# A change to a kernel

A Trainium2 kernel in raw Bass. Each change is traced through the code before it is run; then its result is given, and at the end why.

## The inputs

From the reference program:

~~~python
kernel_name = 'mk_sandwich_d1_jaxref_r4_8b3aa0'
~~~

The reference program's inputs, by name, type and shape:

~~~text
L0_attn_x: float32 [4, 1024, 256]
L0_attn_Wq: float32 [256, 256]
L0_attn_bq: float32 [256]
L0_attn_Wk: float32 [256, 256]
L0_attn_bk: float32 [256]
L0_attn_Wv: float32 [256, 256]
L0_attn_bv: float32 [256]
L0_attn_Wp: float32 [256, 256]
L0_attn_bp: float32 [256]
L0_ffn_w1_w: float32 [1024, 256]
L0_ffn_w1_s: float32 [1024]
L0_ffn_w2_w: float32 [1024, 256]
L0_ffn_w2_s: float32 [1024]
L0_ffn_h1_w: float32 [1024, 1024]
L0_ffn_h1_s: float32 [1024]
L0_ffn_h2_w: float32 [1024, 1024]
L0_ffn_h2_s: float32 [1024]
L0_ffn_w3_w: float32 [256, 1024]
L0_ffn_w3_s: float32 [256]
~~~

## The kernel

This version passes the check below. Parts that the changes do not touch are left out, as marked.

~~~python
# ... lines 1 to 4 stand in the diff
F32R = mybir.dt.float32r
BF16 = mybir.dt.bfloat16
I32 = mybir.dt.int32
ACT = mybir.ActivationFunctionType
ALU = mybir.AluOpType
AX = mybir.AxisListType
P = 128
BATCH, SEQ, DIM = 4, 1024, 256
HEADS, HEAD_DIM = 16, 16
HIDDEN = 1024
TOKENS = BATCH * SEQ
BLK = 512
BLOCKS = TOKENS // BLK
TILES = BLK // P
CT = DIM // P
HT = HIDDEN // P
QUAD = 4
QUADS = BATCH * HEADS // QUAD
ST = SEQ // P
QROWS = QUAD * HEAD_DIM
STACK = 6 * HEAD_DIM
# ... lines 26 to 31 stand in the diff
H1_AT = 2 * CT * HIDDEN
# ... lines 33 to 39 stand in the diff
        dram[name] = nc.dram_tensor(name, shape, dt, kind="Internal").ap()
        return dram[name]
    q_scr = scratch("q_scr", (3, BATCH * DIM, SEQ), BF16)
    k_scr = scratch("k_scr", (3, BATCH * DIM, SEQ), BF16)
    v_scr = scratch("v_scr", (QUADS * P, ST, P), F32)
    m_scr = scratch("m_scr", (3, BATCH * HEADS, SEQ), BF16)
# ... lines 46 to 114 stand in the diff
    k_rows = k_scr.rearrange("s (b c p) t -> s b p c t", p=P, c=CT)
    v_rows = v_scr.rearrange("(b q p) s n -> b q p s n", p=P, q=HEADS // QUAD)
    with ExitStack() as ctx:
        def sb(name, shape, dt):
            return ctx.enter_context(nc.sbuf_tensor(name, shape, dt))
        def sem(name):
            return ctx.enter_context(nc.semaphore(name))
        x_in = [sb(f"x_in{u}", [P, TILES, DIM], F32) for u in range(2)]
        x_norm = [sb(f"x_norm{u}", [P, TILES, DIM], F32) for u in range(2)]
        x_hi = [sb(f"x_hi{u}", [P, CT, BLK], F32R) for u in range(2)]
        x_lo = [sb(f"x_lo{u}", [P, CT, BLK], F32R) for u in range(2)]
# ... lines 126 to 131 stand in the diff
        std = sb("std", [P, TILES], F32)
# ... lines 133 to 138 stand in the diff
        stats_seen = sem("stats_seen")
        var_done = sem("var_done")
# ... lines 141 to 151 left out
        high_done = sem("high_done")
        rest_done = sem("rest_done")
# ... lines 154 to 159 stand in the diff
        block = ctx.enter_context(nc.Block())
        def blocks(eng, first, body):
            first(0, 0, 0)
            with eng.Fori(0, BATCH - 1) as b:
                body((b, 0, 2 * b), (b, 1, 2 * b + 1))
                body((b, 1, 2 * b + 1), (b + 1, 0, 2 * b + 2))
            b = BATCH - 1
            body((b, 0, 2 * b), (b, 1, 2 * b + 1))
            body((b, 1, 2 * b + 1), None)
        @block.sync
        def _(sp):
            def load(n, u):
# ... lines 172 to 180 stand in the diff
                    t0 = u * BLK
                    if not last:
# ... lines 183 to 190 left out
                    for q in range(HEADS // QUAD):
                        sp.dma_start(v_rows[b, q, :, TILES * u:TILES * (u + 1), :],
                                     v_aug[u][:, :, QUAD * q:QUAD * (q + 1), :]
                                     .rearrange("p t h n -> p t (h n)")).then_inc(stored[u], 16)
            first(0, 0, 0)
            with sp.Fori(0, BATCH - 1) as b:
                body(b, False)
# ... lines 198 to 204 stand in the diff
                dve.wait_ge(x_loaded[u], 16 * (b + 1))
                for t in range(TILES):
                    dve.bn_stats(stats[:, t, :], x_in[u][:, t, :]).then_inc(stats_done, 1)
                dve.wait_ge(stats_done, TILES * (n + 1))
                dve.sem_inc(stats_seen, 1)
# ... lines 210 to 222 left out
            def parts(b, u, n):
                dve.wait_ge(qk_copied, QK * (n + 1))
                dve.wait_ge(stored[u], 16 * (STORES * b + 1))
                dve.tensor_copy(part[0][u][:, :, :], qkv[:, 0:QK, :]).then_inc(high_done, 1)
                dve.wait_ge(high_done, n + 1)
                dve.wait_ge(low_done, n + 1)
                dve.tensor_tensor(rest[:, :, :], qkv[:, 0:QK, :], part[0][u][:, :, :],
# ... lines 230 to 237 stand in the diff
                    normalise(*ahead)
# ... lines 239 to 250 stand in the diff
                pool.memset(v_aug[u][:, :, :, HEAD_DIM:HEAD_DIM + 1], 1.0).then_inc(aug_set, 1)
                pool.memset(v_aug[u][:, :, :, HEAD_DIM + 1:], 0.0).then_inc(aug_set, 1)
# ... lines 253 to 258 stand in the diff
                                       ALU.subtract).then_inc(low_done, 1)
        @block.scalar
        def _(act):
            def std_of(b, u, n):
                act.wait_ge(var_done, TILES * (n + 1))
                act.activation(std[:, :], mean_var[:, :, 1], ACT.Sqrt, bias=eps[:, :]).then_inc(std_done, 1)
            def high_of_x(b, u, n):
                act.wait_ge(xT_done, n + 1)
                act.activation(x_hi[u][:, :, :], xT_ps[:, :, :], ACT.Copy).then_inc(hi_done, 1)
            def copy_qkv(b, u, n):
                act.wait_ge(rest_done, n + 1)
                for m in range(MT):
                    act.wait_ge(qkv_done, MT * n + m + 1)
                    if m == QK:
                        act.wait_ge(vT_done, n + 1)
                    act.activation(qkv[:, m, :], qkv_ps[:, m, :], ACT.Identity, bias=bias[:, m:m + 1],
                                   scale=alpha[:, m:m + 1]).then_inc(qk_copied if m < QK else v_copied, 1)
            def copy_v(b, u, n):
                act.wait_ge(vT_done, n + 2)
                act.wait_ge(stored[u], 16 * (STORES * b + 1))
# ... lines 279 to 286 stand in the diff
                copy_qkv(*now)
                copy_v(*now)
                if ahead:
                    high_of_x(*ahead)
            blocks(act, first, body)
        @block.tensor
        def _(pe):
            def turn_x(b, u, n):
                pe.wait_ge(norm_done, TILES * (n + 1))
                pe.wait_ge(lo_done, n)
                for t in range(TILES):
                    for c in range(CT):
                        i = pe.transpose(xT_ps[:, c, t * P:(t + 1) * P],
                                         x_norm[u][:, t, c * P:(c + 1) * P], ident[:, :])
                i.then_inc(xT_done, 1)
            def project_x(b, u, n):
# ... lines 303 to 308 stand in the diff
                        i = pe.matmul(qkv_ps[:, m, :], w, x_lo[u][:, c, :], start=False, stop=(c == CT - 1))
                    i.then_inc(qkv_done, 1)
            def turn_v(b, u, n):
                pe.wait_ge(qk_copied, QK * (n + 1))
                pe.wait_ge(v_copied, CT * (n + 1))
                for t in range(TILES):
                    for c in range(CT):
# ... lines 316 to 332 stand in the diff
            return ctx.enter_context(nc.sbuf_tensor(name, shape, dt))
        def sem(name):
            return ctx.enter_context(nc.semaphore(name))
        q_st = sb("q_st", [STACK, QUAD, SEQ], BF16)
        k_st = sb("k_st", [STACK, QUAD, SEQ], BF16)
        top = sb("top", [P, QUAD * ST], F32)
        neg = sb("neg", [QUAD * ST, P], F32)
        left = sb("left", [QUAD * ST, P], F32)
        left2 = sb("left2", [QUAD * ST, P], F32)
        m_part = sb("m_part", [QUAD * ST, 3, P], BF16)
        s_ps = [ctx.enter_context(nc.psum_tensor(f"s_ps{i}", [P, SEQ], F32)) for i in range(3)]
        t_ps = ctx.enter_context(nc.psum_tensor("t_ps", [QUAD * ST, P], F32))
        loaded = sem("mx_loaded")
        scored = sem("mx_scored")
        reduced = sem("mx_reduced")
        turned = sem("mx_turned")
        stepped = sem("mx_stepped")
        stored = sem("mx_stored")
        block = ctx.enter_context(nc.Block())
# ... lines 352 to 367 stand in the diff
                act.sem_inc(s, 1)
# ... lines 369 to 411 stand in the diff
        def sem(name):
            return ctx.enter_context(nc.semaphore(name))
        q_st = [sb(f"q_st{u}", [STACK_M, QUAD, SEQ], BF16) for u in range(2)]
        k_st = [sb(f"k_st{u}", [STACK_M, QUAD, SEQ], BF16) for u in range(2)]
# ... lines 416 to 418 left out
        s_ps = [ctx.enter_context(nc.psum_tensor(f"sc_ps{i}", [P, SEQ], F32)) for i in range(3)]
        y_ps = ctx.enter_context(nc.psum_tensor("y_ps", [P, SEQ], F32))
        loaded = [sem(f"loaded{u}") for u in range(2)]
        ones_set = sem("ones_set")
        scored = sem("scored")
        probs_ready = sem("probs_ready")
# ... lines 425 to 430 stand in the diff
        @block.sync
        def _(sp):
            def load(g, u):
                for i in range(6):
                    at = slice(i * HEAD_DIM, (i + 1) * HEAD_DIM)
                    for st, scr, s in ((q_st, q_scr, Q_PART[i]), (k_st, k_scr, K_PART[i])):
                        sp.dma_start(st[u][at, :, :], scr[s, bass.ds(g * QROWS, QROWS), :]
                                     .rearrange("(j d) t -> d j t", d=HEAD_DIM)).then_inc(loaded[u], 16)
                sp.dma_start(q_st[u][STACK:STACK_M, :, :],
                             m_scr[:, bass.ds(g * QUAD, QUAD), :]).then_inc(loaded[u], 16)
                sp.dma_start(v_st[u][:, :, :], v_scr[bass.ds(g * P, P), :, :]).then_inc(loaded[u], 16)
            def body(h, last):
                for u in range(2):
                    g = 2 * h + u
                    sp.wait_ge(y_copied, g + 2)
# ... lines 446 to 458 stand in the diff
            for u in range(2):
                pool.sem_inc(y_stored[u], 16)
            for u in range(2):
                pool.memset(k_st[u][STACK:STACK_M, :, :], 1.0).then_inc(ones_set, 1)
# ... lines 463 to 493 left out
        def _(act):
            act.sem_inc(pv_done, 2)
            act.sem_inc(probs_ready, 3)
            with act.Fori(0, QUADS // 2) as h:
                for u in range(2):
                    g = 2 * h + u
                    for s in range(ST):
                        act.wait_ge(pv_done, g * ST + s + 1)
                        for j in range(QUAD):
                            a = s * QUAD + j
                            act.wait_ge(scored, g * N + a + 1)
                            act.activation(probs[s % 2][j][:, :], s_ps[a % 3][:, :], ACT.Exp,
                                           scale=SCALE).then_inc(probs_ready, 1)
        @block.vector
        def _(dve):
            with dve.Fori(0, QUADS // 2) as h:
                for u in range(2):
                    g = 2 * h + u
# ... lines 512 to 518 stand in the diff
    y_heads = y_scr.rearrange("(b h d) t -> b h d t", b=BATCH, d=2 * HEAD_DIM)
    with ExitStack() as ctx:
        def sb(name, shape, dt):
            return ctx.enter_context(nc.sbuf_tensor(name, shape, dt))
        def sem(name):
            return ctx.enter_context(nc.semaphore(name))
        y = sb("y", [P, CT, BLK], F32)
        sums = sb("sums", [HEADS, BLK], F32)
        rsum = sb("rsum", [HEADS, BLK], F32)
        zn = sb("zn", [P, TILES, DIM], F32)
        x1 = [sb(f"x1_{u}", [P, TILES, DIM], F32) for u in range(2)]
# ... lines 530 to 543 left out
        BANKS = 6
# ... lines 545 to 551 stand in the diff
        y_hi_done = sem("y_hi_done")
# ... lines 553 to 584 left out
        def bank_of(t):
            return bank[t % BANKS]
# ... lines 587 to 601 left out
        block = ctx.enter_context(nc.Block())
        def blocks(eng, first, step, end):
            first()
            step(0, 0, (0, 1), None)
            with eng.Fori(0, BATCH - 1) as b:
                step(2 * b + 1, 1, (b + 1, 0), (b, 0))
                step(2 * b + 2, 0, (b + 1, 1), (b, 1))
            step(BLOCKS - 1, 1, None, (BATCH - 1, 0))
# ... lines 610 to 635 stand in the diff
        def _(pe):
# ... lines 637 to 665 left out
            def turn_out(f):
# ... lines 667 to 675 stand in the diff
                for k in range(HT):
# ... lines 677 to 687 left out
            def step(i, u, ahead, behind):
# ... lines 689 to 711 left out
                wide(i, L3_AT, H2_AT, HIDDEN, (6, 7), h_hi[1], h_lo[1], None)
# ... lines 713 to 719 stand in the diff
                act.wait_ge(ln_var_done, TILES * (n + 1))
                act.activation(std[:, :], mean_var[:, :, 1], ACT.Sqrt, bias=eps[:, :]).then_inc(ln_std_done, 1)
# ... lines 722 to 790 left out
        def _(dve):
# ... lines 792 to 798 left out
            def ln_norm(n, dst, src, done):
# ... lines 800 to 802 left out
                for a in range(TILES):
# ... lines 804 to 810 stand in the diff
                dve.wait_ge(spread_done, t + 1)
                dve.tensor_tensor(y[:, :, :], side[:, :, :], y[:, :, :], ALU.mult).then_inc(y_done, 1)
                dve.wait_ge(y_hi_done, t + 1)
# ... lines 814 to 820 stand in the diff
                if not isinstance(t, int) or t >= 2:
# ... lines 822 to 827 stand in the diff
                ln_norm(ln_x1(t), zn, x1[u], x1n_done)
            def low_of_x1(t):
                dve.wait_ge(x2_hi_done, t + 1)
                dve.tensor_tensor(x2_lo[:, :, :], side[:, :, :], x2_hi[:, :, :].bitcast(F32),
                                  ALU.subtract).then_inc(x2_lo_done, 1)
# ... lines 833 to 835 left out
            def out_sum(f, u):
                ln_norm(ln_out(f), o_sb, side_t, o_norm)
                dve.wait_ge(o_norm, TILES * (f + 1))
                dve.tensor_tensor(o_sb[:, :, :], o_sb[:, :, :], x1[u][:, :, :], ALU.add).then_inc(o_done, 1)
# ... lines 840 to 846 stand in the diff
                if layer == 0:
# ... lines 848 to 856 left out
            def step(i, u, ahead, behind):
                t = i + 1
                for n in range(HT):
# ... lines 860 to 862 left out
                    dve.scalar_tensor_tensor(hid[n % 3][:, :], bank_of(2 * n + 1)[:, :],
                                             scales[:, S2_AT + n:S2_AT + n + 1], gate[n % 3][:, :],
# ... lines 865 to 877 stand in the diff
                        high_of_hidden(i, layer, n)
                        if n:
                            low_of_hidden(i, layer, n - 1)
                        if n == 6 and layer == 2 and ahead:
# ... lines 882 to 888 stand in the diff
                out_sum(BLOCKS - 1, (BLOCKS - 1) % 2)
            blocks(dve, first, step, end)
# ... lines 891 to 899 left out
    attn_b = [np.asarray(a) for a in (L0_attn_bq, L0_attn_bk, L0_attn_bv, L0_attn_bp)]
    ffn = [np.asarray(a) for a in (L0_ffn_w1_w, L0_ffn_w2_w, L0_ffn_h1_w, L0_ffn_h2_w, L0_ffn_w3_w)]
    ffn_s = [np.asarray(a) for a in (L0_ffn_w1_s, L0_ffn_w2_s, L0_ffn_h1_s, L0_ffn_h2_s, L0_ffn_w3_s)]
# ... lines 903 to 918 left out
~~~

## The check

Each version is built for the chip and then run in the instruction-level simulator with its race detector on. The run must end, and the outputs must be finite and agree with the reference within bounds. A version can fail by a data race, a semaphore race, a deadlock, NaN or inf, wrong values, a read of memory that it has not written, or a refusal by the build. The simulator fills memory that was never written with NaN and refuses most reads of bytes that still belong to an earlier tile. The race detector takes semaphore waits and drains, with what follows from them, as order. Queue order serves between TensorE's matmuls and transposes, except in the row-tile case below; on another engine it does not order a compute instruction's write after an earlier compute instruction's read, whatever the distance. It also counts as data races, when nothing orders them, two engines on one PSUM bank and 32-partition quadrant, reads included; two matmuls from different row tiles of one tiling mode into one bank and quadrant; and two Pool instructions in which different Q7 cores both read or both write the same 16 partitions, the cores being counted from each operand's start partition. A wait on an engine's compute instruction covers its earlier compute instructions. Most reads of SBUF or PSUM bytes last written under another tensor's name are refused, padding included.

## Change 1, to the kernel above

~~~diff
--- before.py
+++ after.py
@@ -1,4 +1,5 @@
 from contextlib import ExitStack
+from dataclasses import dataclass
 import concourse.bass as bass
 from concourse import mybir
 F32 = mybir.dt.float32
@@ -26,6 +27,9 @@
 STACK_M = STACK + 3
 EPS = 1e-5
 SCALE = HEAD_DIM ** -0.5
+NORMS_LIMIT = (40 / SCALE) ** 2
+NORMS_MARGIN = 1.05
+LOW_BITS = 0xFFF
 Q_PART = [0, 0, 1, 1, 0, 2]
 K_PART = [0, 1, 0, 1, 2, 0]
 W1_AT, W2_AT = 0, CT * HIDDEN
@@ -33,7 +37,20 @@
 H2_AT = H1_AT + HT * HIDDEN
 W3_AT = H2_AT + HT * HIDDEN
 W_ALL = W3_AT + HT * DIM
+W_CHUNK = W_ALL // QUADS
 S1_AT, S2_AT, SH1_AT, SH2_AT, S3_AT, S_ALL = 0, HT, 2 * HT, 3 * HT, 4 * HT, 4 * HT + CT
+@dataclass
+class Constants:
+    signs: object
+    alpha: object
+    bias: object
+    scales: object
+    ident: object
+    spread: object
+    gather: object
+    eps: object
+    top_norms: object
+    wide_range: object
 def layer(nc, x, attn_w, attn_wT, attn_b, ffn_w, ffn_s, out):
     dram = {}
     def scratch(name, shape, dt):
@@ -46,69 +63,30 @@
     y_scr = scratch("y_scr", (QUADS * P, SEQ), F32)
     w_scr = scratch("w_scr", (P, W_ALL), F32)
     with ExitStack() as keep:
-        def sb(name, shape, dt, stack=keep):
-            return stack.enter_context(nc.sbuf_tensor(name, shape, dt))
-        def sem(name, stack=keep):
-            return stack.enter_context(nc.semaphore(name))
+        def sb(name, shape, dt):
+            return keep.enter_context(nc.sbuf_tensor(name, shape, dt))
+        c = Constants(
+            signs=sb("signs", [P, 4, CT, DIM], F32R),
+            alpha=sb("alpha", [P, 4 * CT], F32),
+            bias=sb("bias", [P, 4 * CT], F32),
+            scales=sb("scales", [P, S_ALL], F32),
+            ident=sb("ident", [P, P], F32),
+            spread=sb("spread", [HEADS, CT, P], F32),
+            gather=sb("gather", [P, 2 * CT, 2 * HEADS], BF16),
+            eps=sb("eps", [P, 1], F32),
+            top_norms=sb("top_norms", [2 * HEADS, BLOCKS], F32),
+            wide_range=sb("wide_range", [1, 1], I32),
+        )
+        project(nc, x, attn_w, attn_wT, attn_b, ffn_s, c, q_scr, k_scr, v_scr)
+        bound_scores(nc, c, m_scr)
+        row_maxima(nc, c, q_scr, k_scr, m_scr)
         W = sb("W", [P, W_ALL], F32R)
-        signs = sb("signs", [P, 4, CT, DIM], F32R)
-        alpha = sb("alpha", [P, 4 * CT], F32)
-        bias = sb("bias", [P, 4 * CT], F32)
-        scales = sb("scales", [P, S_ALL], F32)
-        ident = sb("ident", [P, P], F32)
-        spread = sb("spread", [HEADS, CT, P], F32)
-        eps = sb("eps", [P, 1], F32)
-        w_in_scr = sem("w_in_scr")
-        w_loaded = sem("w_loaded")
-        setup(nc, attn_w, attn_wT, attn_b, ffn_w, ffn_s, w_scr, W, signs, alpha, bias, scales,
-              ident, spread, eps, w_in_scr)
-        project(nc, x, signs, alpha, bias, ident, eps, q_scr, k_scr, v_scr, w_scr, W, w_in_scr, w_loaded)
-        row_maxima(nc, q_scr, k_scr, m_scr, ident)
-        attention(nc, q_scr, k_scr, v_scr, m_scr, y_scr)
-        tail_ffn(nc, x, y_scr, W, signs, alpha, bias, scales, ident, spread, eps, out, w_loaded)
-def setup(nc, attn_w, attn_wT, attn_b, ffn_w, ffn_s, w_scr, W, signs, alpha, bias, scales,
-          ident, spread, eps, w_in_scr):
-    with (nc.sbuf_tensor("w_nat", [P, 4 * CT, DIM], F32) as w_nat,
-          nc.sbuf_tensor("w_tr", [P, 4, CT, DIM], F32) as w_tr,
-          nc.sbuf_tensor("abs_sum", [P, 4 * CT], F32) as abs_sum,
-          nc.semaphore("nat_loaded") as nat_loaded, nc.semaphore("tr_loaded") as tr_loaded,
-          nc.semaphore("small_loaded") as small_loaded, nc.semaphore("filled") as filled,
-          nc.semaphore("summed") as summed, nc.Block() as block):
-        @block.sync
-        def _(sp):
-            sp.dma_start(w_tr[:, :, :, :], attn_wT).then_inc(tr_loaded, 16)
-            sp.dma_start(w_nat[:, :, :], attn_w).then_inc(nat_loaded, 16)
-            sp.dma_start(bias[:, :], attn_b).then_inc(small_loaded, 16)
-            sp.dma_start(scales[:, :], ffn_s).then_inc(small_loaded, 16)
-            sp.dma_start(w_scr, ffn_w).then_inc(w_in_scr, 16)
-            sp.wait_ge(small_loaded, 32)
-        @block.scalar
-        def _(act):
-            act.wait_ge(tr_loaded, 16)
-            act.activation(signs[:, :, :, :], w_tr[:, :, :, :], ACT.Sign)
-        @block.vector
-        def _(dve):
-            dve.memset(eps[:, :], EPS)
-            dve.wait_ge(nat_loaded, 16)
-            dve.tensor_reduce(abs_sum[:, :], w_nat[:, :, :], AX.X, ALU.add,
-                              apply_absolute_value=True).then_inc(summed, 1)
-            dve.wait_ge(summed, 1)
-            dve.tensor_scalar(alpha[:, :], abs_sum[:, :], 1.0 / DIM, None, ALU.mult)
-        @block.gpsimd
-        def _(pool):
-            pool.memset(ident[:, :], 0.0).then_inc(filled, 1)
-            pool.memset(spread[:, :, :], 1.0).then_inc(filled, 1)
-            pool.wait_ge(filled, 2)
-            pool.affine_select(out=ident[:, :], in_=ident[:, :], compare_op=ALU.not_equal, fill=1.0,
-                               base=0, pattern=[[-1, P]], channel_multiplier=1)
-            pool.affine_select(out=spread[:, :, :], in_=spread[:, :, :], compare_op=ALU.is_ge, fill=0.0,
-                               base=0, pattern=[[P, CT], [1, P]],
-                               channel_multiplier=-HEAD_DIM).then_inc(filled, 1)
-            pool.wait_ge(filled, 3)
-            pool.affine_select(out=spread[:, :, :], in_=spread[:, :, :], compare_op=ALU.is_ge, fill=0.0,
-                               base=HEAD_DIM - 1, pattern=[[-P, CT], [-1, P]],
-                               channel_multiplier=HEAD_DIM)
-def project(nc, x, signs, alpha, bias, ident, eps, q_scr, k_scr, v_scr, w_scr, W, w_in_scr, w_loaded):
+        w_bits = sb("w_bits", [P, QUADS], F32)
+        attention(nc, q_scr, k_scr, v_scr, m_scr, y_scr, ffn_w, w_scr, W, w_bits)
+        tail_ffn(nc, x, y_scr, c, W, w_bits, out)
+def project(nc, x, attn_w, attn_wT, attn_b, ffn_s, const, q_scr, k_scr, v_scr):
+    signs, alpha, bias, ident, eps, gather = (const.signs, const.alpha, const.bias, const.ident, const.eps,
+                                              const.gather)
     QK = 2 * CT
     x_blk = x.rearrange("b (h t p) c -> (b h) p t c", p=P, t=TILES)
     q_rows = q_scr.rearrange("s (b c p) t -> s b p c t", p=P, c=CT)
@@ -126,6 +104,10 @@
         qkv = sb("qkv", [P, 3 * CT, BLK], F32)
         rest = sb("rest", [P, QK, BLK], F32)
         part = [[sb(f"part{s}{u}", [P, QK, BLK], BF16) for u in range(2)] for s in range(3)]
+        square = sb("square", [P, QK, BLK], BF16)
+        w_nat = sb("w_nat", [P, 4 * CT, DIM], F32)
+        w_tr = sb("w_tr", [P, 4, CT, DIM], F32)
+        abs_sum = sb("abs_sum", [P, 4 * CT], F32)
         v_aug = [sb(f"v_aug{u}", [P, TILES, HEADS, 2 * HEAD_DIM], F32) for u in range(2)]
         stats = sb("stats", [P, TILES, 6], F32)
         mean_var = sb("mean_var", [P, TILES, 2], F32)
@@ -133,6 +115,7 @@
         rstd = sb("rstd", [P, TILES], F32)
         xT_ps = ctx.enter_context(nc.psum_tensor("xT_ps", [P, CT, BLK], F32))
         qkv_ps = ctx.enter_context(nc.psum_tensor("qkv_ps", [P, 3 * CT, BLK], F32))
+        norm_ps = qkv_ps[0:2 * HEADS, 2, :]
         vT_ps = qkv_ps[:, 0:2, :].rearrange("p a (t c) -> p (a t) c", c=DIM)
         x_loaded = [sem(f"x_loaded{u}") for u in range(2)]
         stats_done = sem("stats_done")
@@ -154,6 +137,17 @@
         mid_done = sem("mid_done")
         low_done = sem("low_done")
         aug_set = sem("aug_set")
+        square_done = sem("square_done")
+        norms_done = sem("norms_done")
+        norms_read = sem("norms_read")
+        tr_loaded = sem("tr_loaded")
+        nat_loaded = sem("nat_loaded")
+        small_loaded = sem("small_loaded")
+        signs_done = sem("signs_done")
+        summed = sem("summed")
+        alpha_done = sem("alpha_done")
+        eps_set = sem("eps_set")
+        filled = sem("filled")
         stored = [sem(f"stored{u}") for u in range(2)]
         STORES = 3 * 2 + HEADS // QUAD
         MT = 3 * CT
@@ -172,9 +166,11 @@
                 sp.dma_start(x_in[u][:, :, :], x_blk[n]).then_inc(x_loaded[u], 16)
             def first(b, u, n):
                 load(0, 0)
+                sp.dma_start(w_tr[:, :, :, :], attn_wT).then_inc(tr_loaded, 16)
+                sp.dma_start(w_nat[:, :, :], attn_w).then_inc(nat_loaded, 16)
+                sp.dma_start(bias[:, :], attn_b).then_inc(small_loaded, 16)
                 load(1, 1)
-                sp.wait_ge(w_in_scr, 16)
-                sp.dma_start(W[:, :].bitcast(F32), w_scr).then_inc(w_loaded, 16)
+                sp.dma_start(const.scales[:, :], ffn_s).then_inc(small_loaded, 16)
             def body(b, last):
                 for u in range(2):
                     n = 2 * b + u
@@ -198,7 +194,6 @@
             body(BATCH - 1, True)
             for u in range(2):
                 sp.wait_ge(stored[u], 16 * (STORES * BATCH + 1))
-            sp.wait_ge(w_loaded, 16)
         @block.vector
         def _(dve):
             def normalise(b, u, n):
@@ -230,8 +225,18 @@
                                   ALU.subtract).then_inc(rest_done, 1)
                 dve.wait_ge(rest_done, n + 2)
                 dve.tensor_copy(part[1][u][:, :, :], rest[:, :, :]).then_inc(mid_done, 1)
+            def top_norm(b, u, n):
+                dve.wait_ge(norms_done, n + 2)
+                dve.tensor_reduce(const.top_norms[:, bass.ds(n, 1)], norm_ps, AX.X, ALU.max)\
+                    .then_inc(norms_read, 1)
             def first(b, u, n):
+                dve.memset(eps[:, :], EPS).then_inc(eps_set, 1)
                 normalise(b, u, n)
+                dve.wait_ge(nat_loaded, 16)
+                dve.tensor_reduce(abs_sum[:, :], w_nat[:, :, :], AX.X, ALU.add,
+                                  apply_absolute_value=True).then_inc(summed, 1)
+                dve.wait_ge(summed, 1)
+                dve.tensor_scalar(alpha[:, :], abs_sum[:, :], 1.0 / DIM, None, ALU.mult).then_inc(alpha_done, 1)
                 low_of_x(b, u, n)
             def body(now, ahead):
                 if ahead:
@@ -239,12 +244,33 @@
                 parts(*now)
                 if ahead:
                     low_of_x(*ahead)
+                top_norm(*now)
             blocks(dve, first, body)
         @block.gpsimd
         def _(pool):
+            pool.memset(ident[:, :], 0.0).then_inc(filled, 1)
+            pool.memset(const.spread[:, :, :], 1.0).then_inc(filled, 1)
+            pool.memset(gather[:, :, :], 1.0).then_inc(filled, 1)
+            pool.wait_ge(filled, 3)
+            pool.affine_select(out=ident[:, :], in_=ident[:, :], compare_op=ALU.not_equal, fill=1.0,
+                               base=0, pattern=[[-1, P]], channel_multiplier=1).then_inc(filled, 1)
+            pool.affine_select(out=const.spread[:, :, :], in_=const.spread[:, :, :], compare_op=ALU.is_ge,
+                               fill=0.0, base=0, pattern=[[P, CT], [1, P]],
+                               channel_multiplier=-HEAD_DIM).then_inc(filled, 1)
+            pool.affine_select(out=gather[:, :, :], in_=gather[:, :, :], compare_op=ALU.is_ge, fill=0.0,
+                               base=0, pattern=[[P, QK], [-HEAD_DIM, 2 * HEADS]],
+                               channel_multiplier=1).then_inc(filled, 1)
+            pool.wait_ge(filled, 6)
+            pool.affine_select(out=const.spread[:, :, :], in_=const.spread[:, :, :], compare_op=ALU.is_ge,
+                               fill=0.0, base=HEAD_DIM - 1, pattern=[[-P, CT], [-1, P]],
+                               channel_multiplier=HEAD_DIM).then_inc(filled, 1)
+            pool.affine_select(out=gather[:, :, :], in_=gather[:, :, :], compare_op=ALU.is_ge, fill=0.0,
+                               base=HEAD_DIM - 1, pattern=[[-P, QK], [HEAD_DIM, 2 * HEADS]],
+                               channel_multiplier=-1).then_inc(filled, 1)
             pool.sem_inc(low_done, 1)
             pool.sem_inc(rest_done, 1)
             pool.sem_inc(vT_done, 1)
+            pool.sem_inc(norms_done, 1)
             for u in range(2):
                 pool.sem_inc(stored[u], 16)
             for u in range(2):
@@ -253,6 +279,10 @@
             with pool.Fori(0, BATCH) as b:
                 for u in range(2):
                     n = 2 * b + u
+                    pool.wait_ge(high_done, n + 1)
+                    pool.wait_ge(norms_done, n + 1)
+                    pool.tensor_tensor(square[:, :, :], part[0][u][:, :, :], part[0][u][:, :, :],
+                                       ALU.mult).then_inc(square_done, 1)
                     pool.wait_ge(mid_done, n + 1)
                     pool.wait_ge(stored[u], 16 * (STORES * b + 1))
                     pool.tensor_tensor(part[2][u][:, :, :], rest[:, :, :], part[1][u][:, :, :],
@@ -279,8 +309,14 @@
                 act.activation(v_aug[u][:, :, :, 0:HEAD_DIM], vT_ps.rearrange("p t (h d) -> p t h d", d=HEAD_DIM),
                                ACT.Copy).then_inc(aug_done, 1)
             def first(b, u, n):
+                act.wait_ge(eps_set, 1)
                 std_of(b, u, n)
+                act.wait_ge(tr_loaded, 16)
+                act.activation(signs[:, :, :, :], w_tr[:, :, :, :], ACT.Sign).then_inc(signs_done, 1)
                 high_of_x(b, u, n)
+                act.wait_ge(alpha_done, 1)
+                act.wait_ge(small_loaded, 32)
+                act.wait_ge(aug_set, 4)
             def body(now, ahead):
                 if ahead:
                     std_of(*ahead)
@@ -303,6 +339,8 @@
                 pe.wait_ge(lo_done, n + 1)
                 pe.wait_ge(aug_done, n)
                 for m in range(MT):
+                    if m == 2:
+                        pe.wait_ge(norms_read, n)
                     for c in range(CT):
                         w = signs[:, m // CT, c, (m % CT) * P:(m % CT + 1) * P]
                         pe.matmul(qkv_ps[:, m, :], w, x_hi[u][:, c, :], start=(c == 0), stop=False)
@@ -316,17 +354,76 @@
                         i = pe.transpose(vT_ps[:, t, c * P:(c + 1) * P],
                                          qkv[:, QK + c, t * P:(t + 1) * P], ident[:, :])
                 i.then_inc(vT_done, 1)
+            def sum_squares(b, u, n):
+                pe.wait_ge(square_done, n + 1)
+                for m in range(QK):
+                    i = pe.matmul(norm_ps, gather[:, m, :], square[:, m, :], start=(m == 0), stop=(m == QK - 1))
+                i.then_inc(norms_done, 1)
             def first(b, u, n):
+                pe.wait_ge(filled, 8)
                 turn_x(b, u, n)
+                pe.wait_ge(signs_done, 1)
                 project_x(b, u, n)
             def body(now, ahead):
                 if ahead:
                     turn_x(*ahead)
                 turn_v(*now)
+                sum_squares(*now)
                 if ahead:
                     project_x(*ahead)
             blocks(pe, first, body)
-def row_maxima(nc, q_scr, k_scr, m_scr, ident):
+def bound_scores(nc, const, m_scr):
+    ROWS = BATCH * HEADS
+    with (nc.sbuf_tensor("top_of_blocks", [2 * HEADS, 1], F32) as top,
+          nc.sbuf_tensor("top_qk", [1, 2], F32) as top_qk,
+          nc.sbuf_tensor("product", [1, 1], F32) as product,
+          nc.sbuf_tensor("bound", [1, 1], F32) as bound,
+          nc.sbuf_tensor("ones", [1, ROWS], F32) as ones,
+          nc.sbuf_tensor("zeros", [ROWS, SEQ], BF16) as zeros,
+          nc.sbuf_tensor("shift", [ROWS, SEQ], BF16) as shift,
+          nc.psum_tensor("top_ps", [1, 2 * HEADS], F32) as top_ps,
+          nc.psum_tensor("bound_ps", [ROWS, 1], F32) as bound_ps,
+          nc.semaphore("bd_set") as bd_set, nc.semaphore("bd_top") as bd_top,
+          nc.semaphore("bd_turned") as bd_turned, nc.semaphore("bd_product") as bd_product,
+          nc.semaphore("bd_root") as bd_root, nc.semaphore("bd_spread") as bd_spread,
+          nc.semaphore("bd_shift") as bd_shift, nc.semaphore("bd_stored") as bd_stored,
+          nc.Block() as block):
+        @block.gpsimd
+        def _(pool):
+            pool.memset(ones[:, :], 1.0).then_inc(bd_set, 1)
+            pool.memset(zeros[:, :], 0.0).then_inc(bd_set, 1)
+        @block.vector
+        def _(dve):
+            dve.tensor_reduce(top[:, :], const.top_norms[:, :], AX.X, ALU.max).then_inc(bd_top, 1)
+            dve.wait_ge(bd_turned, 1)
+            dve.tensor_reduce(top_qk[:, :], top_ps[:, :].rearrange("a (s h) -> a s h", s=2), AX.X,
+                              ALU.max).then_inc(bd_top, 1)
+            dve.wait_ge(bd_top, 2)
+            dve.tensor_scalar(product[:, :], top_qk[:, 0:1], top_qk[:, 1:2], NORMS_MARGIN, ALU.mult,
+                              ALU.mult).then_inc(bd_product, 1)
+            dve.wait_ge(bd_product, 1)
+            dve.tensor_scalar(const.wide_range[:, :], product[:, :], NORMS_LIMIT, None, ALU.is_gt)
+            dve.wait_ge(bd_spread, 1)
+            dve.wait_ge(bd_set, 2)
+            dve.tensor_scalar(shift[:, :], zeros[:, :], bound_ps[:, 0:1], None, ALU.subtract).then_inc(bd_shift, 1)
+        @block.scalar
+        def _(act):
+            act.wait_ge(bd_product, 1)
+            act.activation(bound[:, :], product[:, :], ACT.Sqrt).then_inc(bd_root, 1)
+        @block.tensor
+        def _(pe):
+            pe.wait_ge(bd_top, 1)
+            pe.transpose(top_ps[:, :], top[:, :], const.ident[0:2 * HEADS, 0:2 * HEADS]).then_inc(bd_turned, 1)
+            pe.wait_ge(bd_root, 1)
+            pe.wait_ge(bd_set, 2)
+            pe.matmul(bound_ps[:, :], ones[:, :], bound[:, :], start=True, stop=True).then_inc(bd_spread, 1)
+        @block.sync
+        def _(sp):
+            sp.wait_ge(bd_shift, 1)
+            for s, src in enumerate((shift, zeros, zeros)):
+                sp.dma_start(m_scr[s], src[:, :]).then_inc(bd_stored, 16)
+            sp.wait_ge(bd_stored, 48)
+def row_maxima(nc, const, q_scr, k_scr, m_scr):
     rows = m_scr.rearrange("s h (i p) -> (h i) s p", p=P)
     with ExitStack() as ctx:
         def sb(name, shape, dt):
@@ -352,16 +449,18 @@
         N = QUAD * ST
         @block.sync
         def _(sp):
-            with sp.Fori(0, QUADS) as g:
-                sp.wait_ge(turned, g + 1)
-                for i in range(6):
-                    at = slice(i * HEAD_DIM, (i + 1) * HEAD_DIM)
-                    for st, scr, s in ((q_st, q_scr, Q_PART[i]), (k_st, k_scr, K_PART[i])):
-                        sp.dma_start(st[at, :, :], scr[s, bass.ds(g * QROWS, QROWS), :]
-                                     .rearrange("(j d) t -> d j t", d=HEAD_DIM)).then_inc(loaded, 16)
-                sp.wait_ge(stepped, 6 * (g + 1) + 1)
-                sp.dma_start(rows[bass.ds(g * N, N), :, :], m_part[:, :, :]).then_inc(stored, 16)
-            sp.wait_ge(stored, 16 * (QUADS + 1))
+            wide = sp.value_load(const.wide_range[:, :], min_val=0, max_val=1)
+            with sp.If(wide):
+                with sp.Fori(0, QUADS) as g:
+                    sp.wait_ge(turned, g + 1)
+                    for i in range(6):
+                        at = slice(i * HEAD_DIM, (i + 1) * HEAD_DIM)
+                        for st, scr, s in ((q_st, q_scr, Q_PART[i]), (k_st, k_scr, K_PART[i])):
+                            sp.dma_start(st[at, :, :], scr[s, bass.ds(g * QROWS, QROWS), :]
+                                         .rearrange("(j d) t -> d j t", d=HEAD_DIM)).then_inc(loaded, 16)
+                    sp.wait_ge(stepped, 6 * (g + 1) + 1)
+                    sp.dma_start(rows[bass.ds(g * N, N), :, :], m_part[:, :, :]).then_inc(stored, 16)
+                sp.wait_ge(stored, 16 * (QUADS + 1))
         @block.scalar
         def _(act):
             for s in (turned, stepped, reduced):
@@ -369,43 +468,47 @@
             act.sem_inc(stored, 16)
         @block.tensor
         def _(pe):
-            with pe.Fori(0, QUADS) as g:
-                pe.wait_ge(loaded, 16 * 12 * (g + 1))
-                for a in range(N):
-                    j, t = divmod(a, ST)
-                    if a >= 3:
-                        pe.wait_ge(reduced, g * N + a - 1)
-                    else:
-                        pe.wait_ge(reduced, g * N + 1)
-                    for h in range(2):
-                        i = pe.matmul(s_ps[a % 3][:, h * BLK:(h + 1) * BLK], q_st[:, j, t * P:(t + 1) * P],
-                                      k_st[:, j, h * BLK:(h + 1) * BLK], start=True, stop=True)
-                    i.then_inc(scored, 1)
-                pe.wait_ge(reduced, (g + 1) * N + 1)
-                pe.wait_ge(stepped, 6 * g + 1)
-                pe.transpose(t_ps[:, :], top[:, :], ident[:, :]).then_inc(turned, 1)
+            wide = pe.value_load(const.wide_range[:, :], min_val=0, max_val=1)
+            with pe.If(wide):
+                with pe.Fori(0, QUADS) as g:
+                    pe.wait_ge(loaded, 16 * 12 * (g + 1))
+                    for a in range(N):
+                        j, t = divmod(a, ST)
+                        if a >= 3:
+                            pe.wait_ge(reduced, g * N + a - 1)
+                        else:
+                            pe.wait_ge(reduced, g * N + 1)
+                        for h in range(2):
+                            i = pe.matmul(s_ps[a % 3][:, h * BLK:(h + 1) * BLK], q_st[:, j, t * P:(t + 1) * P],
+                                          k_st[:, j, h * BLK:(h + 1) * BLK], start=True, stop=True)
+                        i.then_inc(scored, 1)
+                    pe.wait_ge(reduced, (g + 1) * N + 1)
+                    pe.wait_ge(stepped, 6 * g + 1)
+                    pe.transpose(t_ps[:, :], top[:, :], const.ident[:, :]).then_inc(turned, 1)
         @block.vector
         def _(dve):
-            with dve.Fori(0, QUADS) as g:
-                dve.wait_ge(turned, g + 1)
-                for a in range(N):
-                    dve.wait_ge(scored, g * N + a + 1)
-                    dve.tensor_reduce(top[:, a:a + 1], s_ps[a % 3][:, :], AX.X, ALU.max).then_inc(reduced, 1)
-                dve.wait_ge(turned, g + 2)
-                dve.wait_ge(stored, 16 * (g + 1))
-                k = 6 * g + 1
-                dve.tensor_scalar(neg[:, :], t_ps[:, :], -1.0, None, ALU.mult).then_inc(stepped, 1)
-                dve.wait_ge(stepped, k + 1)
-                dve.tensor_copy(m_part[:, 0, :], neg[:, :]).then_inc(stepped, 1)
-                dve.wait_ge(stepped, k + 2)
-                dve.tensor_tensor(left[:, :], neg[:, :], m_part[:, 0, :], ALU.subtract).then_inc(stepped, 1)
-                dve.wait_ge(stepped, k + 3)
-                dve.tensor_copy(m_part[:, 1, :], left[:, :]).then_inc(stepped, 1)
-                dve.wait_ge(stepped, k + 4)
-                dve.tensor_tensor(left2[:, :], left[:, :], m_part[:, 1, :], ALU.subtract).then_inc(stepped, 1)
-                dve.wait_ge(stepped, k + 5)
-                dve.tensor_copy(m_part[:, 2, :], left2[:, :]).then_inc(stepped, 1)
-def attention(nc, q_scr, k_scr, v_scr, m_scr, y_scr):
+            wide = dve.value_load(const.wide_range[:, :], min_val=0, max_val=1)
+            with dve.If(wide):
+                with dve.Fori(0, QUADS) as g:
+                    dve.wait_ge(turned, g + 1)
+                    for a in range(N):
+                        dve.wait_ge(scored, g * N + a + 1)
+                        dve.tensor_reduce(top[:, a:a + 1], s_ps[a % 3][:, :], AX.X, ALU.max).then_inc(reduced, 1)
+                    dve.wait_ge(turned, g + 2)
+                    dve.wait_ge(stored, 16 * (g + 1))
+                    k = 6 * g + 1
+                    dve.tensor_scalar(neg[:, :], t_ps[:, :], -1.0, None, ALU.mult).then_inc(stepped, 1)
+                    dve.wait_ge(stepped, k + 1)
+                    dve.tensor_copy(m_part[:, 0, :], neg[:, :]).then_inc(stepped, 1)
+                    dve.wait_ge(stepped, k + 2)
+                    dve.tensor_tensor(left[:, :], neg[:, :], m_part[:, 0, :], ALU.subtract).then_inc(stepped, 1)
+                    dve.wait_ge(stepped, k + 3)
+                    dve.tensor_copy(m_part[:, 1, :], left[:, :]).then_inc(stepped, 1)
+                    dve.wait_ge(stepped, k + 4)
+                    dve.tensor_tensor(left2[:, :], left[:, :], m_part[:, 1, :], ALU.subtract).then_inc(stepped, 1)
+                    dve.wait_ge(stepped, k + 5)
+                    dve.tensor_copy(m_part[:, 2, :], left2[:, :]).then_inc(stepped, 1)
+def attention(nc, q_scr, k_scr, v_scr, m_scr, y_scr, ffn_w, w_scr, W, w_bits):
     with ExitStack() as ctx:
         def sb(name, shape, dt):
             return ctx.enter_context(nc.sbuf_tensor(name, shape, dt))
@@ -425,6 +528,11 @@
         pv_done = sem("pv_done")
         y_copied = sem("y_copied")
         y_stored = [sem(f"y_stored{u}") for u in range(2)]
+        w_in_scr = sem("w_in_scr")
+        low_bits = sb("low_bits", [P, W_CHUNK], I32)
+        low_bits_done = sem("low_bits_done")
+        w_seen = sem("w_seen")
+        w_loaded = sem("w_loaded")
         LOADS = 6 * 2 + 1 + 1
         N = QUAD * ST
         block = ctx.enter_context(nc.Block())
@@ -446,13 +554,24 @@
                     sp.dma_start(y_scr[bass.ds(g * P, P), :], y_sb[u][:, :]).then_inc(y_stored[u], 16)
                     if not last:
                         load(g + 2, u)
+                    sp.wait_ge(w_in_scr, 16 * (g + 1))
+                    sp.sem_inc(w_seen, 1)
+                    sp.dma_start(W[:, bass.ds(g * W_CHUNK, W_CHUNK)].bitcast(F32),
+                                 w_scr[:, bass.ds(g * W_CHUNK, W_CHUNK)]).then_inc(w_loaded, 16)
+                    if not (last and u):
+                        to_scratch(g + 1)
+            def to_scratch(g):
+                sp.dma_start(w_scr[:, bass.ds(g * W_CHUNK, W_CHUNK)],
+                             ffn_w[:, bass.ds(g * W_CHUNK, W_CHUNK)]).then_inc(w_in_scr, 16)
             load(0, 0)
             load(1, 1)
+            to_scratch(0)
             with sp.Fori(0, QUADS // 2 - 1) as h:
                 body(h, False)
             body(QUADS // 2 - 1, True)
             for u in range(2):
                 sp.wait_ge(y_stored[u], 16 * (QUADS // 2 + 1))
+            sp.wait_ge(w_loaded, 16 * QUADS)
         @block.gpsimd
         def _(pool):
             pool.sem_inc(y_copied, 1)
@@ -512,7 +631,14 @@
                     dve.wait_ge(pv_done, 2 + (g + 1) * ST)
                     dve.wait_ge(y_stored[u], 16 * (h + 1))
                     dve.tensor_copy(y_sb[u][:, :], y_ps[:, :]).then_inc(y_copied, 1)
-def tail_ffn(nc, x, y_scr, W, signs, alpha, bias, scales, ident, spread, eps, out, w_loaded):
+                    dve.wait_ge(w_loaded, 16 * (g + 1))
+                    dve.tensor_scalar(low_bits[:, :], W[:, bass.ds(g * W_CHUNK, W_CHUNK)].bitcast(I32), LOW_BITS,
+                                      None, ALU.bitwise_and).then_inc(low_bits_done, 1)
+                    dve.wait_ge(low_bits_done, g + 1)
+                    dve.tensor_reduce(w_bits[:, bass.ds(g, 1)], low_bits[:, :], AX.X, ALU.max)
+def tail_ffn(nc, x, y_scr, const, W, w_bits, out):
+    signs, alpha, bias, scales, ident, spread, eps = (const.signs, const.alpha, const.bias, const.scales,
+                                                      const.ident, const.spread, const.eps)
     x_blk = x.rearrange("b (h t p) c -> (b h) p t c", p=P, t=TILES)
     o_blk = out.rearrange("b (h t p) c -> (b h) p t c", p=P, t=TILES)
     y_blk = y_scr.rearrange("(b c a d) t -> b c a d t", b=BATCH, c=CT, d=2 * HEAD_DIM)
@@ -545,7 +671,13 @@
         bank = [ctx.enter_context(nc.psum_tensor(f"ffn_ps{a}", [P, BLK], F32)) for a in range(BANKS)]
         side = ctx.enter_context(nc.psum_tensor("side_ps", [P, CT, BLK], F32))
         side_t = side[:, :, :].rearrange("p a (t c) -> p (a t) c", c=DIM)
-        tail_loaded = sem("tail_loaded")
+        top_row_bits = sb("top_row_bits", [P, 1], F32)
+        any_low = sb("any_low", [1, 1], I32)
+        top_bits = sb("top_bits", [1, 1], F32)
+        y_loaded = sem("y_loaded")
+        x_loaded = [sem(f"xr_loaded{u}") for u in range(2)]
+        bits_done = sem("bits_done")
+        bits_turned = sem("bits_turned")
         rsum_done = sem("rsum_done")
         spread_done = sem("spread_done")
         y_done = sem("y_done")
@@ -610,26 +742,29 @@
             end()
         @block.sync
         def _(sp):
-            def load_tail(t, b, u):
+            def load_y(t, b, u):
                 sp.wait_ge(zT_done, t)
+                for c in range(CT):
+                    sp.dma_start(y[:, c, :], y_blk[b, c, :, 0:HEAD_DIM, u * BLK:(u + 1) * BLK])\
+                        .then_inc(y_loaded, 16)
+                sp.dma_start(sums[:, :], y_heads[b, :, HEAD_DIM, u * BLK:(u + 1) * BLK]).then_inc(y_loaded, 16)
+            def load_x(t, u):
                 if not isinstance(t, int) or t >= 2:
                     sp.wait_ge(o_done, t - 1)
-                for c in range(CT):
-                    sp.dma_start(y[:, c, :], y_blk[b, c, :, 0:HEAD_DIM, u * BLK:(u + 1) * BLK])\
-                        .then_inc(tail_loaded, 16)
-                sp.dma_start(sums[:, :], y_heads[b, :, HEAD_DIM, u * BLK:(u + 1) * BLK]).then_inc(tail_loaded, 16)
-                sp.dma_start(x1[u][:, :, :], x_blk[t]).then_inc(tail_loaded, 16)
+                sp.dma_start(x1[u][:, :, :], x_blk[t]).then_inc(x_loaded[u], 16)
             def store(f):
                 sp.wait_ge(o_done, f + 1)
                 sp.dma_start(o_blk[f], o_sb[:, :, :]).then_inc(o_stored, 16)
             def first():
-                load_tail(0, 0, 0)
-                load_tail(1, 0, 1)
+                load_y(0, 0, 0)
+                load_x(0, 0)
             def step(i, u, ahead, behind):
+                if ahead:
+                    load_y(i + 1, *ahead)
                 if behind:
                     store(i - 1)
-                if ahead and not (isinstance(i, int) and i == 0):
-                    load_tail(i + 1, *ahead)
+                if ahead:
+                    load_x(i + 1, 1 - u)
             blocks(sp, first, step, lambda: store(BLOCKS - 1))
             sp.wait_ge(o_stored, 16 * BLOCKS)
         @block.tensor
@@ -667,9 +802,9 @@
                 turn_back(oT, (oT_copied, CT * (f + 1)), oT_turned)
             def tile(i, t, w_at, width, m, chunks, hi, lo):
                 for k, last in chunks:
-                    w = W[:, w_at + k * width + m * P:w_at + k * width + (m + 1) * P]
-                    pe.matmul(bank_of(t)[:, :], w, hi[:, k, :], start=(k == 0), stop=False)
-                    mm = pe.matmul(bank_of(t)[:, :], w, lo[:, k, :], start=False, stop=last)
+                    w = W[:, w_at + k * width + m * P:w_at + k * width + (m + 1) * P].bitcast(form)
+                    pe.matmul(bank_of(t)[:, :], w, hi[:, k, :].bitcast(form), start=(k == 0), stop=False)
+                    mm = pe.matmul(bank_of(t)[:, :], w, lo[:, k, :].bitcast(form), start=False, stop=last)
                     if last:
                         mm.then_inc(tile_done, 1)
             def wide(i, t0, w_at, width, ms, hi, lo, done_before):
@@ -713,7 +848,16 @@
                 wide(i, OUT_AT, W3_AT, DIM, (0, 1), h_hi[0], h_lo[0], 3 * HT * i + 2 * HT)
             def end():
                 turn_out(BLOCKS - 1)
-            blocks(pe, first, step, end)
+            pe.wait_ge(bits_done, 1)
+            pe.transpose(side[0:1, 0, 0:P], top_row_bits[:, :], ident[:, :]).then_inc(bits_turned, 1)
+            pe.wait_ge(bits_done, 3)
+            inexact = pe.value_load(any_low[:, :], min_val=0, max_val=1)
+            with pe.If(inexact):
+                form = F32
+                blocks(pe, first, step, end)
+            with pe.Else():
+                form = F32R
+                blocks(pe, first, step, end)
         @block.scalar
         def _(act):
             def ln_std(n):
@@ -804,7 +948,7 @@
                     dve.tensor_scalar(dst[:, a, :], src[:, a, :], mean_var[:, a, 0:1], rstd[:, a:a + 1],
                                       ALU.subtract, ALU.mult).then_inc(done, 1)
             def inverse_sums(t):
-                dve.wait_ge(tail_loaded, 16 * 4 * (t + 1))
+                dve.wait_ge(y_loaded, 16 * (CT + 1) * (t + 1))
                 dve.wait_ge(spread_done, t)
                 dve.reciprocal(rsum[:, :], sums[:, :]).then_inc(rsum_done, 1)
             def divide_y(t):
@@ -814,7 +958,7 @@
                 dve.wait_ge(y_done, t + 1)
                 dve.tensor_tensor(y_lo[:, :, :], y[:, :, :], y_hi[:, :, :].bitcast(F32),
                                   ALU.subtract).then_inc(y_lo_done, 1)
-            def residual(t, u):
+            def residual(t, b, u):
                 dve.wait_ge(zT_done, t + 1)
                 ln_stats(ln_z(t), side_t)
                 dve.wait_ge(x2T_done, t)
@@ -822,6 +966,7 @@
                     dve.wait_ge(o_stored, 16 * (t - 1))
                 ln_norm(ln_z(t), zn, side_t, zn_done)
                 dve.wait_ge(zn_done, TILES * (t + 1))
+                dve.wait_ge(x_loaded[u], 16 * (b + 1))
                 dve.tensor_tensor(x1[u][:, :, :], x1[u][:, :, :], zn[:, :, :], ALU.add).then_inc(x1_done, 1)
                 dve.wait_ge(x1_done, t + 1)
                 ln_stats(ln_x1(t), x1[u])
@@ -840,7 +985,7 @@
             def first():
                 inverse_sums(0)
                 divide_y(0)
-                residual(0, 0)
+                residual(0, 0, 0)
                 low_of_x1(0)
             def low_of_hidden(i, layer, n):
                 a = 0 if layer != 1 else 1
@@ -865,13 +1010,14 @@
                                              ALU.mult, ALU.mult).then_inc(prod_done, 1)
                     if n:
                         low_of_hidden(i, 0, n - 1)
+                    if n == 1 and ahead:
+                        inverse_sums(t)
                     if n == 4 and behind:
                         out_stats(i - 1)
                     if n == 6 and behind:
                         out_sum(i - 1, 1 - u)
                 low_of_hidden(i, 0, HT - 1)
                 if ahead:
-                    inverse_sums(t)
                     divide_y(t)
                 for layer in (1, 2):
                     for n in range(HT):
@@ -882,7 +1028,12 @@
                             low_of_x1(t)
                     low_of_hidden(i, layer, HT - 1)
                     if layer == 1 and ahead:
-                        residual(t, 1 - u)
+                        residual(t, *ahead)
+            dve.tensor_reduce(top_row_bits[:, :], w_bits[:, :], AX.X, ALU.max).then_inc(bits_done, 1)
+            dve.wait_ge(bits_turned, 1)
+            dve.tensor_reduce(top_bits[:, :], side[0:1, 0, 0:P], AX.X, ALU.max).then_inc(bits_done, 1)
+            dve.wait_ge(bits_done, 2)
+            dve.tensor_scalar(any_low[:, :], top_bits[:, :], 0.0, None, ALU.is_gt).then_inc(bits_done, 1)
             def end():
                 out_stats(BLOCKS - 1)
                 dve.wait_ge(o_stored, 16 * (BLOCKS - 1))
~~~

### Trace

1. Hunks in order.
- Constants: `NORMS_LIMIT` = (40/0.25)² = 25600, `LOW_BITS`, `W_CHUNK` = 22528/16 = 1408, dataclass `Constants`.
- `layer`: `setup` removed; `W` and `w_bits` are allocated after `row_maxima`.
- `project`: the setup work moves in; adds `square`, `norm_ps` (bank 2 of `qkv_ps`, partitions 0-31) and `top_norms`; semaphores `norms_done`, `norms_read`, `square_done`, `filled`, `eps_set`, `alpha_done` and others.
- `bound_scores`: new block, writes `wide_range` and `m_scr`.
- `row_maxima`: bodies under `If(wide)`.
- `attention`: weight chunks through `w_scr` to `W`, plus `low_bits` and `w_bits`.
- `tail_ffn`: loads split into `y_loaded` and `x_loaded[u]`; PE If/Else over `form`; `inverse_sums(t)` moved to n == 1.

2. Setup work in `project`. Are constants read before they exist? `filled` reaches 3 after the memsets, 6 after the first selects, 8 after the last two. Pool waits at 3 and 6, and PE at 8 before using `ident` and `gather`. ACT waits `eps_set` before `std_of` and `tr_loaded` before Sign; PE waits `signs_done` before `project_x`. ACT waits `alpha_done` and `small_loaded` 32, the sum of both small DMAs, before `copy_qkv`. A cycle? DVE sets eps, then normalises with ACT's std, then computes alpha, then waits for `hi_done`. ACT gives `hi_done` before waiting on `alpha_done`. No cycle.

3. `gather` contents: ones where 0 <= p + 128m - 16h <= 15. For m = 0, h = 0..7; for m = 2, h = 16..23. So rows 0-15 are q heads and 16-31 are k heads. The matmul is K=128, M=32, N=512, bf16 operands, fp32 output in one bank: legal.

4. Bank 2 sharing. At tile n PE runs `turn_v`, which waits `qk_copied` 4(n+1) and `v_copied` 2(n+1), so ACT has read bank 2 before `sum_squares` writes it. DVE reads after `norms_done` n+2 (one from Pool, n+1 from PE). `project_x(n+1)` waits `norms_read` n+1 at m == 2. For n = 0 that wait is 0; for n = 7 `top_norm` still runs. ACT's `copy_v` reads banks 0 and 1, not 2. Closed by `pe.wait_ge(norms_read, n)`.

5. `square` and `part[0][u]`. Pool overwrites `square` only after `norms_done` n+1, meaning PE has read tile n-1's. DVE rewrites `part[0][u]` at n+2, after `top_norm(n)` waited `norms_done` n+2, which follows Pool's read at n. Does DVE stall PE? The order is normalise(n+1), parts(n), low_of_x(n+1), top_norm(n). `sum_squares(n)` needs only Pool, which needs `high_done`; PE then reaches `project_x(n+1)` and meets `lo_done`. No cycle.

6. `bound_scores`. The reduce over [32, 8] reads columns all written by eight `top_norm` calls. The transpose is [32,1] to [1,32]; the K=1 matmul spreads the root to [64,1]. `bd_top` is 1 for PE and 2 for DVE's own wait. The pointer scalar `bound_ps[:, 0:1]` in PSUM is legal on VectorE; the Trainium skill's VectorE and PSUM pages allow pointer scalars and do not count them as a PSUM tensor input. `zeros` and `ones` are covered by `bd_set` 2, and the DMAs follow `bd_shift`. The `with` nests 18 managers (7 SBUF, 2 PSUM, 8 semaphores, 1 block), under Python's limit of 20.

7. Do the values hold? In the narrow case the shift is one constant, -bound rounded to bf16, for every row, so softmax cancels it. The bound is at most 160 before SCALE, so exponents stay near or above -80, about 1.8e-35, which is normal fp32. Parts 1 and 2 of `m_scr` are zeros. In the wide case `row_maxima` runs and overwrites `m_scr`. All three engines branch on the same `wide_range`, written in the preceding block. The sums do not underflow.

8. Weight chunks. SP at g waits `y_copied` g+2, then `w_in_scr` 16(g+1), then sends chunk g to `W`. `to_scratch(g+1)` follows that wait, so one is in flight. The last is g = 14 issuing 15; g = 15 issues none. 16 × 1408 = 22528, the whole of W. `w_loaded` ends at 256.

9. `low_bits` is a single buffer, and the `tensor_reduce` at g carries no increment. Does the `tensor_scalar` at g+1 race with that read? The y copy of g+1 comes after the reduce on DVE and increments `y_copied`; SP waits for g+3 before sending chunk g+1; DVE waits `w_loaded` 16(g+2) before writing `low_bits`. A wait on the copy covers the earlier reduce, so the write is ordered. That chain also keeps one chunk in flight on `w_loaded`, which answers the DMA page's warning about a shared semaphore.

10. Space. The passing version held W (88 KiB) through `project`; this one does not, while adding 4 + 8 + 8 KiB. `attention` already ran beside W and gains 5.5 KiB and little else. Some of its tensors are left out, so its full total cannot be formed; the visible ones leave wide room.

11. Tail start. `top_row_bits` [128,1] is transposed into `side[0:1, 0, 0:P]`; DVE reads after `bits_turned`; PE waits `bits_done` 3 before `value_load` and before any later write to `side`. `form` is bound before each `blocks` call, and `tile` reads it as an enclosing variable. With low 12 bits zero F32R is used, otherwise fp32. Both are legal at N=512.

12. Split loads. `y_loaded` gains 48 per tile, and `inverse_sums(t)` waits 48(t+1). `load_y(i+1)` waits `zT_done` i+1, after tile i's y was used. `load_x(i+1, 1-u)` waits `o_done` i, so `out_sum(i-1)` has read that x1. Residual counts: t=1 waits 16 on slot 1; t=2 (b=1) waits 32 on slot 0; t=7 waits 64 on slot 1. In step i, SP issues `load_y` before `store(i-1)`, so DVE's n == 1 wait does not need `o_done` i. No deadlock.

13. The moved `inverse_sums(t)`. Before, `rsum_done` t+1 came after `out_sum(i-1)` read `side_t` at n == 6. Now it comes at n == 1. Could PE's spread write `side` while DVE still reads it? For i = 0 DVE's `low_of_x1(0)` precedes n == 1 and covers ACT's read through `x2_hi_done`. For i >= 1 the closing line would be a PE wait on `o_norm` or `o_done` before the spread; those lines are left out. Nothing printed shows the wait missing. `rsum` itself is guarded by `spread_done` t.

14. Weighing. No printed line gives a failure. The riskiest new visible access is the `low_bits` rewrite, closed by `dve.wait_ge(w_loaded, 16 * (g + 1))` through `y_copied`. The remaining doubt is the order of the spread against `side_t`, in unprinted lines. The forecast is a pass.

Verdict before the run: it passes the check (chance of passing: 77 in 100).

### Result

The version passed the check.

## Why change 1 passed

A near version failed with a semaphore race:

~~~text
SemaphoreRace: DVE (I-7375) waits for semaphore $162 xr_loaded >= 16, which can be met by SP (I-2448) (incremented it to 16) and also by SP (I-2453) (incremented it to 32): on hardware the wait may pass after either.
~~~

From that version to this one:

~~~diff
--- before.py
+++ after.py
@@ -676,5 +676,5 @@
         top_bits = sb("top_bits", [1, 1], F32)
         y_loaded = sem("y_loaded")
-        x_loaded = sem("xr_loaded")
+        x_loaded = [sem(f"xr_loaded{u}") for u in range(2)]
         bits_done = sem("bits_done")
         bits_turned = sem("bits_turned")
@@ -752,5 +752,5 @@
                 if not isinstance(t, int) or t >= 2:
                     sp.wait_ge(o_done, t - 1)
-                sp.dma_start(x1[u][:, :, :], x_blk[t]).then_inc(x_loaded, 16)
+                sp.dma_start(x1[u][:, :, :], x_blk[t]).then_inc(x_loaded[u], 16)
             def store(f):
                 sp.wait_ge(o_done, f + 1)
@@ -959,5 +959,5 @@
                 dve.tensor_tensor(y_lo[:, :, :], y[:, :, :], y_hi[:, :, :].bitcast(F32),
                                   ALU.subtract).then_inc(y_lo_done, 1)
-            def residual(t, u):
+            def residual(t, b, u):
                 dve.wait_ge(zT_done, t + 1)
                 ln_stats(ln_z(t), side_t)
@@ -967,5 +967,5 @@
                 ln_norm(ln_z(t), zn, side_t, zn_done)
                 dve.wait_ge(zn_done, TILES * (t + 1))
-                dve.wait_ge(x_loaded, 16 * (t + 1))
+                dve.wait_ge(x_loaded[u], 16 * (b + 1))
                 dve.tensor_tensor(x1[u][:, :, :], x1[u][:, :, :], zn[:, :, :], ALU.add).then_inc(x1_done, 1)
                 dve.wait_ge(x1_done, t + 1)
@@ -986,5 +986,5 @@
                 inverse_sums(0)
                 divide_y(0)
-                residual(0, 0)
+                residual(0, 0, 0)
                 low_of_x1(0)
             def low_of_hidden(i, layer, n):
@@ -1029,5 +1029,5 @@
                     low_of_hidden(i, layer, HT - 1)
                     if layer == 1 and ahead:
-                        residual(t, 1 - u)
+                        residual(t, *ahead)
             dve.tensor_reduce(top_row_bits[:, :], w_bits[:, :], AX.X, ALU.max).then_inc(bits_done, 1)
             dve.wait_ge(bits_turned, 1)
~~~

The easiest place to break was the residual input's own semaphore. SP issues `load_x(0, 0)` in `first()`. In step 0 it issues `load_x(1, 1)`, and `if not isinstance(t, int) or t >= 2:` skips the `o_done` wait for t = 1. The `load_y(1, 0, 1)` before it waits only for `zT_done` 1, and nothing in that waits for the first x load. Both x loads can be in flight together.

The near version counted both on one `x_loaded`. Its message says the DVE wait `xr_loaded >= 16` can be met by either of two SP increments. The wait is the one in `residual(0, 0)`, since `16 * (t + 1)` is 16 only for t = 0, and counts of 16 and 32 are left by the first two loads, which are these. The DMA page gives the same rule: one semaphore per in-flight slot, since completions of different DMAs are not ordered.

Here `then_inc(x_loaded[u], 16)` and `dve.wait_ge(x_loaded[u], 16 * (b + 1))` give each slot its own count. On slot 0 the next load is t = 2. It waits `o_done` 1, which `out_sum(0, 0)` gives after `residual(0, 0, 0)` has passed its wait for 16. On slot 1, t = 3 waits `o_done` 2, given after `residual(1, 0, 1)`. So each semaphore has one load in flight. `residual(t, *ahead)` passes the matching b and u: 32 on slot 0 at t = 2, and 64 on slot 1 at t = 7.

On a chip. No chip run of this version is shown, and a pass in the simulator leaves that open.

The trace in hindsight. The forecast was right. Step 12 decided the tail: its slot counts (16 at t = 1, 32 at t = 2, 64 at t = 7) recount correctly, and its `o_done` order is the one that separates two loads of a slot. It did not ask whether loads 0 and 1 overlap on a semaphore, which is the near version's fault, and step 14 named `low_bits` as the riskiest access instead. Step 9 did apply the shared-semaphore warning, but only to `w_loaded`.

Step 13 rested on left-out lines for the spread against `side_t`; the pass settles that doubt for the simulator, as it does step 10's space total, which was not formed. The wide-range branch of step 7 is not shown to have run.

To carry over. When a combined load is split and one part's first two transfers, into alternating buffers, are issued with no wait for the first between them, check that each buffer has its own semaphore and that its next load follows the consumer's wait or the completion of the loads which that wait counts.
